# A change to a kernel

A Trainium2 kernel in Tile for eight cores. Each change is traced through the code before it is run; then its result is given, and at the end why.

## The inputs

From the reference program:

~~~python
kernel_name = 'mk_hybrid_d1_jaxref_r4_dce767'
_drawn_inputs = setup_float32
def setup_float32(seed: int=0):
    np.random.seed(seed)
    _w = jnp.asarray
    def _L0_attn_a_setup():
        import jax, jax.numpy as jnp
        import numpy as np
        B, L, D, H = (8, 1024, 256, 16)
        DK = D // H
        key = jax.random.key(0)
        x = jax.random.normal(key, (B, L, D), dtype=jnp.float32)
        return {'x': x}
    _L0_attn_a_in = _L0_attn_a_setup()
    def _L0_attn_b_setup():
        import jax, jax.numpy as jnp
        import numpy as np
        import math
        B, T, C = (4, 512, 256)
        H, DQK, DV = (16, 64, 64)
        key = jax.random.key(0)
        k1, k2, k3, k4, k5 = jax.random.split(key, 5)
        x_q = jax.random.normal(k1, (B, T, C), dtype=jnp.float32)
        w_q = jax.random.normal(k2, (H, DQK, C), dtype=jnp.float32) / math.sqrt(C)
        w_k = jax.random.normal(k3, (H, DQK, C), dtype=jnp.float32) / math.sqrt(C)
        w_v = jax.random.normal(k4, (H, DV, C), dtype=jnp.float32) / math.sqrt(C)
        w_o = jax.random.normal(k5, (DV * H, C), dtype=jnp.float32) / math.sqrt(C)
        return {'x_q': x_q, 'w_q': w_q, 'w_k': w_k, 'w_v': w_v, 'w_o': w_o}
    _L0_attn_b_in = _L0_attn_b_setup()
    def _L0_ffn_setup():
        import jax, jax.numpy as jnp
        import numpy as np
        NUM_EXPERTS = 8
        EXPERT_CAPACITY = 2.0
        DIM = 256
        HIDDEN_DIM = 1024
        key = jax.random.key(0)
        k_x, k_g, k_w1, k_w2 = jax.random.split(key, 4)
        n, t, d, f, e = (8, 256, DIM, HIDDEN_DIM, NUM_EXPERTS)
        x = jax.random.normal(k_x, (n, t, d), dtype=jnp.float32)
        gate_w = jax.random.normal(k_g, (e, d), dtype=jnp.float32) * 0.02
        w1 = jax.random.normal(k_w1, (e, d, f), dtype=jnp.float32) * 0.02
        w2 = jax.random.normal(k_w2, (e, f, d), dtype=jnp.float32) * 0.02
        return {'x': x, 'gate_w': gate_w, 'w1': w1, 'w2': w2}
    _L0_ffn_in = _L0_ffn_setup()
    _d = {'L0_attn_a_x': _L0_attn_a_in['x'], 'L0_attn_b_w_q': _L0_attn_b_in['w_q'], 'L0_attn_b_w_k': _L0_attn_b_in['w_k'], 'L0_attn_b_w_v': _L0_attn_b_in['w_v'], 'L0_attn_b_w_o': _L0_attn_b_in['w_o'], 'L0_ffn_gate_w': _L0_ffn_in['gate_w'], 'L0_ffn_w1': _L0_ffn_in['w1'], 'L0_ffn_w2': _L0_ffn_in['w2']}
    _x0 = _d['L0_attn_a_x']
    _d['L0_attn_a_x'] = jax.random.normal(jax.random.fold_in(jax.random.key(0), 1), (4, 1024, 256), dtype=_x0.dtype)
    del _x0
    return _d
def setup_float32(seed=0):
    import zlib
    import numpy as np
    out = dict(_drawn_inputs(seed))
    spreads = {}
    factors = {}
    for name, (base, spread) in spreads.items():
        noise = np.random.default_rng([zlib.crc32(name.encode()), seed]).standard_normal(out[name].shape)
        drawn = base * np.exp(spread * noise) if base else spread * noise
        out[name] = jnp.asarray(drawn.astype(out[name].dtype))
    for name, factor in factors.items():
        out[name] = (out[name] * factor).astype(out[name].dtype)
    return out
def setup_inputs():
    return {k: jnp.asarray(v).astype(jnp.bfloat16) for k, v in setup_float32(0).items()}
~~~

## The kernel

This version passes the check below.

~~~python
import numpy as np
from concourse import bass, mybir, masks
import concourse.tile as tile
from concourse.libnrt import (
    PhysicalAddress,
    get_dma_mask_from_physical,
    logical_to_physical_core_id,
)
F32 = mybir.dt.float32
BF16 = mybir.dt.bfloat16
I32 = mybir.dt.int32
ALU = mybir.AluOpType
ACTF = mybir.ActivationFunctionType
AX = mybir.AxisListType
POOL = mybir.EngineType.Pool
PI = float(np.pi)
GROUPS = [list(range(8))]
K = 256
NT = 8
NG = 16
ROUNDS = 5
def input_shard_spec():
    b = ("core_a", "core_b")
    return {
        "L0_attn_a_x": (b, None, None),
        "L0_attn_b_w_q": ("hbm", None, None),
        "L0_attn_b_w_k": ("hbm", None, None),
        "L0_attn_b_w_v": ("hbm", None, None),
        "L0_attn_b_w_o": ("hbm", None),
        "L0_ffn_w1": ("hbm", None, None),
        "L0_ffn_w2": ("hbm", None, None),
    }
def phys_of(logical, node_id_4):
    return logical_to_physical_core_id(logical, node_id_4 & 1, trn_type="TRN2")
class Kern:
    def __init__(self, tc, ins, outs):
        self.tc, self.nc, self.ins, self.out = tc, tc.nc, ins, outs[0]
    def send(self, transfers_of, dsts, srcs, count):
        tc = self.tc
        with tc.collective(replica_groups=GROUPS, shared_outs=dsts, sems=1, alternate_barrier_sems=True) as cc:
            for arm in tc.SwitchCoreId([POOL], n=256):
                lg = arm.logical
                rank, first = lg % 8, lg - lg % 8
                me = arm.pa.phys
                todo = transfers_of(rank)
                per = 16 // max(1, len(todo))
                taken, out = 0, []
                for to, dst, src in todo:
                    ph = phys_of(first + to, arm.node_id_4)
                    free = get_dma_mask_from_physical(me, ph) & ~taken
                    mine = [e for e in range(16) if free >> e & 1][:per]
                    assert len(mine) == per
                    m = sum(1 << e for e in mine)
                    taken |= m
                    pa = PhysicalAddress.from_phys(ph)
                    out.append(
                        bass.RemoteDMATransfer(
                            dma_engine_mask=m,
                            srcs=[src],
                            dsts=[bass.Dst(dst, rid=pa.rid, pnc=pa.pnc, write_sem=cc.sems[0].sem)],
                            alu_op=bass.HOSTGEN_ALU_COPY,
                        )
                    )
                if out:
                    cc.remote_dma_fused(out)
            cc.wait_inc(cc.sems[0], count, acquire=dsts)
    def rsqrt(self, out, var, n):
        nc = self.nc
        v = self.sm.tile([128, n], F32, name="rs_v")
        y = self.sm.tile([128, n], F32, name="rs_y")
        t = self.sm.tile([128, n], F32, name="rs_t")
        ib = self.sm.tile([128, n], I32, name="rs_i")
        nc.vector.tensor_scalar(out=v[:], in0=var, scalar1=1e-5, scalar2=None, op0=ALU.add)
        nc.vector.tensor_scalar(
            out=ib[:], in0=v[:].bitcast(I32), scalar1=-0.5, scalar2=float(0x5F3759DF),
            op0=ALU.mult, op1=ALU.add,
        )
        cur = ib[:].bitcast(F32)
        for it in range(3):
            nc.vector.tensor_tensor(out=t[:], in0=cur, in1=cur, op=ALU.mult)
            nc.vector.scalar_tensor_tensor(out=t[:], in0=t[:], scalar=-0.5, in1=v[:], op0=ALU.mult, op1=ALU.mult)
            dst = out if it == 2 else y[:]
            nc.vector.scalar_tensor_tensor(out=dst, in0=t[:], scalar=1.5, in1=cur, op0=ALU.add, op1=ALU.mult)
            cur = y[:]
    def layernorm(self, x, name):
        nc = self.nc
        st = self.sm.tile([128, NT, 6], F32, name="ln_st")
        mv = self.sm.tile([128, NT, 2], F32, name="ln_mv")
        rstd = self.sm.tile([128, NT], F32, name="ln_rstd")
        xn = self.act.tile([128, NT, 256], BF16, name=name, tag="xn")
        for b in range(NT):
            nc.vector.bn_stats(out=st[:, b, :], in_=x[:, b, :])
        for b in range(NT):
            nc.vector.bn_aggr(out=mv[:, b, :], in_=st[:, b, :])
        self.rsqrt(rstd[:], mv[:, :, 1], NT)
        for b in range(NT):
            nc.vector.tensor_scalar(
                out=xn[:, b, :], in0=x[:, b, :], scalar1=mv[:, b, 0:1], scalar2=rstd[:, b : b + 1],
                op0=ALU.subtract, op1=ALU.mult,
            )
        return xn
    def ps1(self, name, dtype=F32, shape=None):
        return self.psum.tile(shape or ([128, 512] if dtype == F32 else [128, 1024]), dtype, name=name, tag="one", bufs=4)
    def ps2(self, name, shape):
        return self.psum.tile(shape, F32, name=name, tag="two", bufs=2)
    def transposed(self, xn):
        nc = self.nc
        xt = self.act.tile([128, 2, 1024], BF16, name="xt", tag="xt")
        for c in range(2):
            ps = self.ps1("ps_xt", BF16)
            for b in range(NT):
                nc.tensor.transpose(ps[:, b * 128 : b * 128 + 128], xn[:, b, c * 128 : c * 128 + 128], self.ident[:])
            (nc.vector.tensor_copy if c == 0 else nc.scalar.copy)(xt[:, c, :], ps[:])
        return xt
    def setup(self):
        nc, ins = self.nc, self.ins
        cp = self.const
        self.x = cp.tile([128, NT, 256], BF16, name="x")
        xv = ins["L0_attn_a_x"][0, :, :].rearrange("(b p) d -> p b d", p=128)
        nc.sync.dma_start(out=self.x[:, 0:4, :], in_=xv[:, 0:4, :])
        nc.scalar.dma_start(out=self.x[:, 4:8, :], in_=xv[:, 4:8, :])
        half_sp = nc.sync.snap(nc.sync.partition_id() % 2)
        self.half_dve = nc.vector.snap(nc.vector.partition_id() % 2)
        self.xo = cp.tile([128, 4, 256], BF16, name="xo")
        nc.sync.dma_start(out=self.xo[:], in_=xv[:, bass.ds(half_sp * 4, 4), :])
        gw = ins["L0_ffn_gate_w"]
        self.gw = cp.tile([8, 256], BF16, name="gw")
        nc.sync.dma_start(out=self.gw[0:4, :], in_=gw[bass.ds(half_sp * 4, 4), :])
        nc.sync.dma_start(out=self.gw[4:8, :], in_=gw[bass.ds(4 - half_sp * 4, 4), :])
        self.wraw = self.act.tile([128, 3, 4, 256], BF16, name="wraw", tag="P")
        for i, n in enumerate(("q", "k", "v")):
            nc.sync.dma_start(
                out=self.wraw[:, i], in_=ins["L0_attn_b_w_" + n].rearrange("h d c -> (h d) c").rearrange("(a p) c -> p a c", p=128)
            )
        self.wo = cp.tile([128, 4, 256], BF16, name="wo")
        nc.sync.dma_start(out=self.wo[:], in_=ins["L0_attn_b_w_o"].rearrange("(a p) c -> p a c", p=128))
        self.w1 = cp.tile([128, 4, 2, 1024], BF16, name="w1")
        self.w2 = cp.tile([128, 4, 8, 256], BF16, name="w2")
        for e in range(4):
            nc.sync.dma_start(out=self.w1[:, e], in_=ins["L0_ffn_w1"][e, :, :].rearrange("(k p) f -> p k f", p=128))
            nc.sync.dma_start(out=self.w2[:, e], in_=ins["L0_ffn_w2"][e, :, :].rearrange("(k p) f -> p k f", p=128))
        self.ident = cp.tile([128, 128], BF16, name="ident")
        masks.make_identity(nc, self.ident[:])
        self.ones = cp.tile([128, 128], BF16, name="ones")
        nc.vector.memset(self.ones[:], 1.0)
        self.upper = cp.tile([128, 128], BF16, name="upper")
        nc.gpsimd.affine_select(
            out=self.upper[:], in_=self.ones[:], compare_op=ALU.is_ge, fill=0.0, base=0,
            pattern=[[1, 128]], channel_multiplier=-1,
        )
        it = cp.tile([128, 256], I32, name="iota_i")
        nc.gpsimd.iota(it[:], pattern=[[1, 256]], base=0, channel_multiplier=0)
        self.iota = cp.tile([128, 256], BF16, name="iota")
        nc.vector.tensor_copy(self.iota[:], it[:])
        self.g0 = cp.tile([128, NG], F32, name="g0")
        self.gw0 = cp.tile([128, NG], F32, name="gw0")
        for k in range(NG):
            nc.vector.memset(self.g0[:, k : k + 1], 0.0 if k == 0 else 2.0 ** (k - NG))
            nc.vector.memset(
                self.gw0[:, k : k + 1],
                2.0 ** (1 - NG) if k == 0 else (1.5 if k == NG - 1 else 2.0 ** (k - NG)),
            )
        self.gfrac = cp.tile([128, ROUNDS, NG], F32, name="gfrac")
        for r in range(ROUNDS):
            nc.vector.tensor_scalar(
                out=self.gfrac[:, r, :], in0=it[:, 0:NG], scalar1=float(NG) ** -(r + 1), scalar2=None, op0=ALU.mult
            )
        self.gT = cp.tile([128, 2, 8], BF16, name="gT")
        ps = self.ps1("ps_g", BF16)
        for c in range(2):
            nc.tensor.transpose(ps[:, c * 8 : c * 8 + 8], self.gw[:, c * 128 : c * 128 + 128], self.ident[0:8, 0:8])
        nc.vector.tensor_copy(self.gT[:], ps[:, 0:16].rearrange("p (c e) -> p c e", c=2))
        self.wT = cp.tile([128, 3, 2, 512], BF16, name="wT")
        for i in range(3):
            ps = self.ps1("ps_w", BF16)
            for c in range(2):
                for a in range(4):
                    nc.tensor.transpose(
                        ps[:, c * 512 + a * 128 : c * 512 + a * 128 + 128],
                        self.wraw[:, i, a, c * 128 : c * 128 + 128], self.ident[:],
                    )
            nc.scalar.copy(self.wT[:, i].rearrange("p c f -> p (c f)"), ps[:])
    def stage_a(self):
        nc, tc = self.nc, self.tc
        xn = self.layernorm(self.x, "xn_a")
        mp = self.sm.tile([128, 4, 16], F32, name="mp")
        nc.vector.tensor_reduce(
            out=mp[:], in_=xn[:, bass.ds(self.half_dve * 4, 4), :].rearrange("p b (h k) -> p b k h", k=16),
            axis=AX.X, op=ALU.add,
        )
        mall = self.const.tile([128, 8, 64], F32, name="mall")
        with tc.collective(replica_groups=GROUPS, shared_outs=[mall[:]], sems=1) as cc:
            inc = cc.remote_dma_broadcast_einops(
                mall[:], mp[:].rearrange("p b k -> p (b k)"), remote_sem=cc.sems[0], repeat="R p f -> S p R f"
            )
            cc.wait_inc(cc.sems[0], inc, acquire=[mall[:]])
        mv = mall[:].rearrange("p (b h) f -> p b h f", b=4)
        m2 = self.sm.tile([128, 2, 2, 64], F32, name="m2")
        nc.vector.tensor_tensor(out=m2[:], in0=mv[:, 0:2], in1=mv[:, 2:4], op=ALU.add)
        m1 = self.sm.tile([128, 2, 64], F32, name="m1")
        nc.vector.tensor_tensor(out=m1[:], in0=m2[:, 0], in1=m2[:, 1], op=ALU.add)
        mb = self.sm.tile([128, 128], BF16, name="mb")
        nc.vector.tensor_scalar(out=mb[:], in0=m1[:].rearrange("p h f -> p (h f)"), scalar1=1.0 / 64, scalar2=None, op0=ALU.mult)
        mo = self.sm.tile([128, 64], BF16, name="mo")
        nc.vector.tensor_copy(mo[:], mb[:, bass.ds(self.half_dve * 64, 64)])
        mT = self.act.tile([16, 12, 128], BF16, name="mT")
        for q in range(2):
            n = 8 if q == 0 else 4
            src = mb if q == 0 else mo
            ps = self.ps1("ps_m", BF16)
            for b in range(n):
                nc.tensor.transpose(ps[0:16, b * 128 : b * 128 + 128], src[:, b * 16 : b * 16 + 16], self.ident[:])
            nc.vector.tensor_copy(
                mT[:, q * 8 : q * 8 + n, :].rearrange("k b t -> k (b t)"), ps[0:16, 0 : n * 128]
            )
        ab = self.act.tile([128, 4, 1024], BF16, name="ab", tag="b8a")
        s2 = self.act.tile([128, 4, 1024], BF16, name="s2", tag="b8b")
        nmx = self.sm.tile([128, 4], F32, name="nmx")
        for i in range(4):
            ps = self.ps2("ps_ang", [128, 1024])
            for h in range(2):
                nc.tensor.matmul(
                    ps[:, h * 512 : h * 512 + 512], lhsT=mT[:, 8 + i, :],
                    rhs=mT[:, h * 4 : h * 4 + 4, :].rearrange("k b t -> k (b t)"), start=True, stop=True,
                )
            nc.vector.tensor_scalar(out=ab[:, i, :], in0=ps[:], scalar1=PI, scalar2=-PI, op0=ALU.min, op1=ALU.max)
        for i in range(4):
            nc.scalar.activation(out=ab[:, i, :], in_=ab[:, i, :], func=ACTF.Sin, scale=0.5)
        for i in range(4):
            nc.vector.tensor_tensor(out=s2[:, i, :], in0=ab[:, i, :], in1=ab[:, i, :], op=ALU.mult)
            nc.vector.tensor_reduce(out=nmx[:, i : i + 1], in_=s2[:, i, :], axis=AX.X, op=ALU.max, negate=True)
        es = self.sm.tile([128, 4], F32, name="es")
        ri = self.sm.tile([128, 4], F32, name="ri")
        eT = self.act.tile([128, 8, 512], BF16, name="eT", tag="b8c")
        for i in range(4):
            nc.scalar.activation(
                out=ab[:, i, :], in_=s2[:, i, :], func=ACTF.Exp, bias=nmx[:, i : i + 1], accum_out=es[:, i : i + 1]
            )
        nc.vector.reciprocal(ri[:], es[:])
        x1o = self.act.tile([128, 4, 256], BF16, name="x1o")
        for i in range(4):
            ps = self.ps1("ps_eT", BF16)
            for j in range(NT):
                nc.tensor.transpose(ps[:, j * 128 : j * 128 + 128], ab[:, i, j * 128 : j * 128 + 128], self.ident[:])
            (nc.vector.tensor_copy if i % 2 else nc.scalar.copy)(
                eT[:, :, i * 128 : i * 128 + 128], ps[:].rearrange("p (j t) -> p j t", j=8)
            )
            po = self.ps1("ps_o")
            for j in range(NT):
                nc.tensor.matmul(
                    po[:, 0:256], lhsT=eT[:, j, i * 128 : i * 128 + 128], rhs=xn[:, j, :], start=j == 0, stop=j == NT - 1
                )
            nc.vector.scalar_tensor_tensor(
                out=x1o[:, i, :], in0=po[:, 0:256], scalar=ri[:, i : i + 1], in1=self.xo[:, i, :], op0=ALU.mult, op1=ALU.add
            )
        x1 = self.act.tile([128, NT, 256], BF16, name="x1")
        def plan(rank):
            h = rank % 2
            dst = x1[:, h * 4 : h * 4 + 4, :]
            return [(rank, dst, x1o[:]), (rank ^ 1, dst, x1o[:])]
        self.send(plan, [x1[:]], [x1o[:]], 16)
        return x1
    def ffn(self, xr, lay):
        nc = self.nc
        xn = self.layernorm(xr, "xn_f%d" % lay)
        xt = self.transposed(xn)
        ps = self.ps1("ps_sc")
        for b in range(NT):
            for c in range(2):
                nc.tensor.matmul(
                    ps[:, b * 8 : b * 8 + 8], lhsT=xt[:, c, b * 128 : b * 128 + 128], rhs=self.gT[:, c, :],
                    start=c == 0, stop=c == 1,
                )
        sc = ps[:, 0:64].rearrange("p (b e) -> p b e", e=8)
        mx = self.sm.tile([128, NT], F32, name="g_mx")
        d = self.sm.tile([128, NT, 8], F32, name="g_d")
        sm = self.sm.tile([128, NT], F32, name="g_sm")
        p = self.sm.tile([128, NT, 4], F32, name="g_p")
        nc.vector.tensor_reduce(out=mx[:], in_=sc, axis=AX.X, op=ALU.max)
        nc.vector.tensor_tensor(out=d[:], in0=sc, in1=mx[:].unsqueeze(2).to_broadcast([128, NT, 8]), op=ALU.subtract)
        nc.scalar.activation(out=d[:], in_=d[:], func=ACTF.Exp)
        nc.vector.tensor_reduce(out=sm[:], in_=d[:], axis=AX.X, op=ALU.add)
        nc.vector.reciprocal(sm[:], sm[:])
        nc.vector.tensor_tensor(
            out=p[:], in0=d[:, :, 0:4], in1=sm[:].unsqueeze(2).to_broadcast([128, NT, 4]), op=ALU.mult
        )
        lo = self.sm.tile([128, 4], F32, name="s_lo")
        w0 = self.sm.tile([128, 4], F32, name="s_w0")
        thr = self.sm.tile([128, 4, NG], F32, name="s_thr")
        gr = self.sm.tile([128, ROUNDS, 4, NG], F32, name="s_gr")
        tmp = self.sm.tile([128, 4, NG], F32, name="s_tmp")
        mk = self.sm.tile([128, NT, 4, NG], BF16, name="s_mk")
        pbc = p[:].unsqueeze(3).to_broadcast([128, NT, 4, NG])
        def count(thr_ap):
            for h in range(1):
                nc.vector.tensor_tensor(
                    out=mk[:].rearrange("p b e k -> p b (e k)").rearrange("p b (e k) -> p b e k", e=4),
                    in0=pbc, in1=thr_ap.unsqueeze(1).to_broadcast([128, NT, 4, NG]), op=ALU.is_ge,
                )
            pc = self.ps1("ps_cnt")
            for b in range(NT):
                nc.tensor.matmul(
                    pc[:, 0:64], lhsT=self.ones[:], rhs=mk[:, b].rearrange("p e k -> p (e k)"),
                    start=b == 0, stop=b == NT - 1,
                )
            return pc[:, 0:64].rearrange("p (e k) -> p e k", k=NG)
        g0 = self.g0[:].unsqueeze(1).to_broadcast([128, 4, NG])
        cnt = count(g0)
        nc.vector.scalar_tensor_tensor(out=tmp[:], in0=cnt, scalar=K - 0.5, in1=g0, op0=ALU.is_ge, op1=ALU.mult)
        nc.vector.tensor_reduce(out=lo[:], in_=tmp[:], axis=AX.X, op=ALU.max)
        nc.vector.scalar_tensor_tensor(
            out=tmp[:], in0=cnt, scalar=K - 0.5, in1=self.gw0[:].unsqueeze(1).to_broadcast([128, 4, NG]),
            op0=ALU.is_ge, op1=ALU.mult,
        )
        nc.vector.tensor_reduce(out=w0[:], in_=tmp[:], axis=AX.X, op=ALU.max)
        for e in range(4):
            nc.vector.tensor_scalar(
                out=gr[:, :, e, :], in0=self.gfrac[:], scalar1=w0[:, e : e + 1], scalar2=None, op0=ALU.mult
            )
        for r in range(ROUNDS):
            nc.vector.tensor_tensor(
                out=thr[:], in0=gr[:, r], in1=lo[:].unsqueeze(2).to_broadcast([128, 4, NG]), op=ALU.add
            )
            cnt = count(thr[:])
            nc.vector.scalar_tensor_tensor(out=tmp[:], in0=cnt, scalar=K - 0.5, in1=thr[:], op0=ALU.is_ge, op1=ALU.mult)
            nc.vector.tensor_reduce(out=lo[:], in_=tmp[:], axis=AX.X, op=ALU.max)
        hi = self.sm.tile([128, 4], F32, name="s_hi")
        nc.vector.scalar_tensor_tensor(
            out=hi[:], in0=w0[:], scalar=float(NG) ** -ROUNDS, in1=lo[:], op0=ALU.mult, op1=ALU.add
        )
        m8 = self.sm.tile([128, NT, 8], BF16, name="s_m8")
        bc = lambda a: a.unsqueeze(1).to_broadcast([128, NT, 4])
        nc.vector.tensor_tensor(out=m8[:, :, 0:4], in0=p[:], in1=bc(hi[:]), op=ALU.is_ge)
        nc.vector.tensor_tensor(out=m8[:, :, 4:8], in0=p[:], in1=bc(lo[:]), op=ALU.is_ge)
        nc.vector.tensor_tensor(out=m8[:, :, 4:8], in0=m8[:, :, 4:8], in1=m8[:, :, 0:4], op=ALU.subtract)
        pcs = self.ps1("ps_cs")
        m8f = m8[:].rearrange("p b e -> p (b e)")
        nc.tensor.matmul(pcs[:, 0:64], lhsT=self.upper[:], rhs=m8f, start=True, stop=False, skip_group_check=True)
        for s in range(1, NT):
            nc.tensor.matmul(
                pcs[:, s * 8 : 64], lhsT=self.ones[:], rhs=m8f[:, 0 : 64 - s * 8], start=False, stop=s == NT - 1,
                skip_group_check=True,
            )
        png = self.ps1("ps_ng")
        for b in range(NT):
            nc.tensor.matmul(png[:, 0:4], lhsT=self.ones[:], rhs=m8[:, b, 0:4], start=b == 0, stop=b == NT - 1)
        R = self.sm.tile([128, 4], F32, name="s_R")
        nc.vector.tensor_scalar(out=R[:], in0=png[:, 0:4], scalar1=-1.0, scalar2=float(K), op0=ALU.mult, op1=ALU.add)
        cs = pcs[:, 0:64].rearrange("p (b e) -> p b e", e=8)
        sl = self.sm.tile([128, NT, 4], F32, name="s_sl")
        kp = self.sm.tile([128, NT, 4], F32, name="s_kp")
        nc.vector.tensor_tensor(out=sl[:], in0=cs[:, :, 4:8], in1=bc(R[:]), op=ALU.min)
        nc.vector.tensor_tensor(out=sl[:], in0=sl[:], in1=cs[:, :, 0:4], op=ALU.add)
        nc.vector.tensor_tensor(out=kp[:], in0=cs[:, :, 4:8], in1=bc(R[:]), op=ALU.is_le)
        nc.vector.tensor_tensor(out=kp[:], in0=kp[:], in1=m8[:, :, 4:8], op=ALU.mult)
        nc.vector.tensor_tensor(out=kp[:], in0=kp[:], in1=m8[:, :, 0:4], op=ALU.add)
        nc.vector.tensor_tensor(out=sl[:], in0=sl[:], in1=kp[:], op=ALU.mult)
        nc.vector.tensor_scalar(out=sl[:], in0=sl[:], scalar1=-1.0, scalar2=None, op0=ALU.add)
        P = self.act.tile([128, NT, 4, K], BF16, name="P", tag="P")
        for b in range(NT):
            for e in range(4):
                nc.vector.tensor_scalar(
                    out=P[:, b, e, :], in0=self.iota[:], scalar1=sl[:, b, e : e + 1], scalar2=None, op0=ALU.is_equal
                )
        xin = self.act.tile([128, 2, 4, K], BF16, name="xin", tag="xin")
        for ep in range(2):
            for c in range(2):
                ps = self.ps1("ps_gx")
                for b in range(NT):
                    nc.tensor.matmul(
                        ps[:], lhsT=xn[:, b, c * 128 : c * 128 + 128],
                        rhs=P[:, b, ep * 2 : ep * 2 + 2, :].rearrange("p e s -> p (e s)"), start=b == 0, stop=b == NT - 1,
                    )
                (nc.vector.tensor_copy if c else nc.scalar.copy)(
                    xin[:, c, ep * 2 : ep * 2 + 2, :].rearrange("p e s -> p (e s)"), ps[:]
                )
        G = self.act.tile([128, NT, 4, K], BF16, name="G", tag="G")
        for e in range(4):
            for b in range(NT):
                nc.vector.tensor_scalar(
                    out=G[:, b, e, :], in0=self.iota[:], scalar1=sl[:, b, e : e + 1], scalar2=p[:, b, e : e + 1],
                    op0=ALU.is_equal, op1=ALU.mult,
                )
        GT = self.act.tile([128, 4, 2, 1024], BF16, name="GT", tag="GT")
        h2 = self.act.tile([128, 4, 2, 256], BF16, name="h2", tag="h2")
        for e in range(4):
            hT = self.act.tile([128, 8, K], BF16, name="hT", tag="hT", bufs=2)
            for f2 in range(4):
                ps = self.ps1("ps_h")
                for f in (2 * f2, 2 * f2 + 1):
                    for c in range(2):
                        nc.tensor.matmul(
                            ps[:, (f % 2) * K : (f % 2) * K + K], lhsT=self.w1[:, e, c, f * 128 : f * 128 + 128],
                            rhs=xin[:, c, e, :], start=c == 0, stop=c == 1,
                        )
                nc.scalar.activation(
                    out=hT[:, 2 * f2 : 2 * f2 + 2, :].rearrange("p f s -> p (f s)"), in_=ps[:], func=ACTF.Gelu
                )
            ps = self.ps1("ps_h2")
            for s in range(2):
                for f in range(8):
                    nc.tensor.matmul(
                        ps[:, s * 256 : s * 256 + 256], lhsT=hT[:, f, s * 128 : s * 128 + 128], rhs=self.w2[:, e, f, :],
                        start=f == 0, stop=f == 7,
                    )
            nc.vector.tensor_copy(h2[:, e].rearrange("p s d -> p (s d)"), ps[:])
            for s in range(2):
                ps = self.ps1("ps_gt", BF16)
                for b in range(NT):
                    nc.tensor.transpose(
                        ps[:, b * 128 : b * 128 + 128], G[:, b, e, s * 128 : s * 128 + 128], self.ident[:]
                    )
                nc.vector.tensor_copy(GT[:, e, s, :], ps[:])
        yb = self.act.tile([128, NT, 256], BF16, name="yb", tag="yb")
        xy = self.act.tile([128, NT, 256], F32, name="xy", tag="xy")
        for b2 in range(4):
            ps = self.ps1("ps_y")
            for b in (2 * b2, 2 * b2 + 1):
                n = 0
                for e in range(4):
                    for s in range(2):
                        nc.tensor.matmul(
                            ps[:, (b % 2) * 256 : (b % 2) * 256 + 256], lhsT=GT[:, e, s, b * 128 : b * 128 + 128],
                            rhs=h2[:, e, s, :], start=n == 0, stop=n == 7,
                        )
                        n += 1
            psv = ps[:].rearrange("p (b d) -> p b d", b=2)
            nc.scalar.copy(yb[:, 2 * b2 : 2 * b2 + 2, :], psv)
            nc.vector.tensor_tensor(out=xy[:, 2 * b2 : 2 * b2 + 2, :], in0=psv, in1=xr[:, 2 * b2 : 2 * b2 + 2, :], op=ALU.add)
        return yb, xy
    def pair_sum(self, yb, xy, name):
        nc = self.nc
        yp = self.act.tile([128, NT, 256], BF16, name=name + "_p", tag="yp")
        self.send(lambda r: [(r ^ 1, yp[:], yb[:])], [yp[:]], [yb[:]], 16)
        x = self.act.tile([128, NT, 256], F32, name=name, tag="xres")
        nc.vector.tensor_tensor(out=x[:], in0=xy[:], in1=yp[:], op=ALU.add)
        return x
    def attention(self, xr):
        nc = self.nc
        xn = self.layernorm(xr, "xn_b")
        xt = self.transposed(xn)
        qT = self.act.tile([128, 4, 1024], BF16, name="qT", tag="b8a")
        kT = self.act.tile([128, 4, 1024], BF16, name="kT", tag="b8b")
        v = self.act.tile([128, NT, 8, 65], BF16, name="v", tag="G")
        nc.gpsimd.memset(v[:, :, :, 64:65], 1.0)
        for i, t in ((0, qT), (1, kT)):
            for a in range(4):
                for h in range(2):
                    ps = self.ps1("ps_qk")
                    for c in range(2):
                        nc.tensor.matmul(
                            ps[:], lhsT=self.wT[:, i, c, a * 128 : a * 128 + 128], rhs=xt[:, c, h * 512 : h * 512 + 512],
                            start=c == 0, stop=c == 1,
                        )
                    (nc.vector.tensor_copy if i else nc.scalar.copy)(t[:, a, h * 512 : h * 512 + 512], ps[:])
        for b in range(NT):
            ps = self.ps1("ps_v")
            for c in range(2):
                nc.tensor.matmul(
                    ps[:], lhsT=xt[:, c, b * 128 : b * 128 + 128], rhs=self.wT[:, 2, c, :], start=c == 0, stop=c == 1
                )
            nc.vector.tensor_copy(v[:, b, :, 0:64], ps[:].rearrange("p (h d) -> p h d", h=8))
        y = self.act.tile([128, NT, 512], BF16, name="y_at", tag="b8c")
        yT = self.act.tile([128, 4, 1024], BF16, name="yT_at", tag="GT")
        ob = self.act.tile([128, NT, 256], BF16, name="ob", tag="yb")
        xy = self.act.tile([128, NT, 256], F32, name="xy_at", tag="xy")
        for th in range(2):
            for hp in range(4):
                py = [self.ps1("ps_ya"), self.ps1("ps_yb")]
                nsb = 4 * th + 4
                for sb in range(nsb):
                    t0 = max(sb * 128, th * 512)
                    w = th * 512 + 512 - t0
                    ps = self.ps2("ps_s", [128, 2, 512])
                    for u in range(2):
                        r = slice(u * 64, u * 64 + 64)
                        nc.tensor.matmul(
                            ps[:, u, 0:w], lhsT=kT[r, hp, sb * 128 : sb * 128 + 128], rhs=qT[r, hp, t0 : t0 + w],
                            start=True, stop=True,
                        )
                    E = self.act.tile([128, 2, 512], BF16, name="E", tag="E", bufs=4)
                    nc.scalar.activation(out=E[:, :, 0:w], in_=ps[:, :, 0:w], func=ACTF.Exp, scale=0.125)
                    if sb * 128 >= th * 512:
                        nc.vector.tensor_tensor(
                            out=E[:, :, 0:128], in0=E[:, :, 0:128],
                            in1=self.upper[:].unsqueeze(1).to_broadcast([128, 2, 128]), op=ALU.mult,
                        )
                    for u in range(2):
                        for tb in range(max(sb, 4 * th), 4 * th + 4):
                            o = (tb - 4 * th) * 65
                            nc.tensor.matmul(
                                py[u][:, o : o + 65], lhsT=E[:, u, tb * 128 - t0 : tb * 128 - t0 + 128],
                                rhs=v[:, sb, hp * 2 + u, :], start=sb == 0 and tb == 4 * th, stop=sb == nsb - 1,
                                skip_group_check=True,
                            )
                for u in range(2):
                    pv = py[u][:, 0:260].rearrange("p (b d) -> p b d", d=65)
                    rc = self.sm.tile([128, 4], F32, name="a_rc")
                    nc.vector.reciprocal(rc[:], pv[:, :, 64])
                    h = hp * 2 + u
                    nc.vector.tensor_tensor(
                        out=y[:, 4 * th : 4 * th + 4, h * 64 : h * 64 + 64], in0=pv[:, :, 0:64],
                        in1=rc[:].unsqueeze(2).to_broadcast([128, 4, 64]), op=ALU.mult,
                    )
            for a in range(4):
                ps = self.ps1("ps_yT", BF16)
                for b in range(4):
                    nc.tensor.transpose(
                        ps[:, b * 128 : b * 128 + 128], y[:, 4 * th + b, a * 128 : a * 128 + 128], self.ident[:]
                    )
                nc.vector.tensor_copy(yT[:, a, th * 512 : th * 512 + 512], ps[:, 0:512])
            for b2 in range(2 * th, 2 * th + 2):
                ps = self.ps1("ps_wo")
                for b in (2 * b2, 2 * b2 + 1):
                    for a in range(4):
                        nc.tensor.matmul(
                            ps[:, (b % 2) * 256 : (b % 2) * 256 + 256], lhsT=yT[:, a, b * 128 : b * 128 + 128],
                            rhs=self.wo[:, a, :], start=a == 0, stop=a == 3,
                        )
                psv = ps[:].rearrange("p (b d) -> p b d", b=2)
                nc.scalar.copy(ob[:, 2 * b2 : 2 * b2 + 2, :], psv)
                nc.vector.tensor_tensor(out=xy[:, 2 * b2 : 2 * b2 + 2, :], in0=psv, in1=xr[:, 2 * b2 : 2 * b2 + 2, :], op=ALU.add)
        return ob, xy
    def finish(self, yb, xy):
        nc = self.nc
        yp = self.act.tile([128, 4, 256], BF16, name="yp_f")
        def plan(rank):
            h = (rank ^ 1) % 2
            return [(rank ^ 1, yp[:], yb[:, 4 * h : 4 * h + 4, :])]
        self.send(plan, [yp[:]], [yb[:]], 16)
        fo = self.act.tile([128, 4, 256], BF16, name="fo")
        nc.vector.tensor_tensor(
            out=fo[:], in0=xy[:, bass.ds(self.half_dve * 4, 4), :], in1=yp[:], op=ALU.add
        )
        fin = self.act.tile([128, 8, 4, 256], BF16, name="fin", tag="P")
        with self.tc.collective(replica_groups=GROUPS, shared_outs=[fin[:]], sems=1) as cc:
            inc = cc.remote_dma_broadcast_einops(
                fin[:].rearrange("p r b d -> p r (b d)"), fo[:].rearrange("p b d -> p (b d)"),
                remote_sem=cc.sems[0], repeat="R p f -> S p R f",
            )
            cc.wait_inc(cc.sems[0], inc, acquire=[fin[:]])
        ov = self.out.rearrange("n (h b p) d -> p n h b d", p=128, h=2)
        for r in range(8):
            (nc.sync if r % 2 else nc.scalar).dma_start(out=ov[:, r // 2, r % 2], in_=fin[:, r])
    def run(self):
        tc, nc = self.tc, self.nc
        with (
            tc.sbuf_pool(name="const", bufs=1) as self.const,
            tc.sbuf_pool(name="act", bufs=1) as self.act,
            tc.sbuf_pool(name="sm", bufs=2) as self.sm,
            tc.psum_pool(name="psum", bufs=1) as self.psum,
        ):
            self.setup()
            x1 = self.stage_a()
            x2 = self.pair_sum(*self.ffn(x1, 0), "x2")
            x3 = self.pair_sum(*self.attention(x2), "x3")
            self.finish(*self.ffn(x3, 1))
def kernel(tc, ins, outs):
    Kern(tc, ins, outs).run()
~~~

## The check

Each version is built for the chip and then run in the instruction-level simulator with its race detector on. The run must end, and the outputs must be finite and agree with the reference within bounds. A version can fail by a data race, a semaphore race, a deadlock, NaN or inf, wrong values, a read of memory that it has not written, or a refusal by the build. The simulator fills memory that was never written with NaN and refuses most reads of bytes that still belong to an earlier tile. Tile gives a tile its slot at its first write; tiles of one tag take their slots in the order in which the code first writes them, while other ready work may be reordered; a deadlock over slots is found when the kernel is built.

## Change 1, to the kernel above

~~~diff
--- before.py
+++ after.py
@@ -49,7 +49,6 @@
                     ph = phys_of(first + to, arm.node_id_4)
                     free = get_dma_mask_from_physical(me, ph) & ~taken
                     mine = [e for e in range(16) if free >> e & 1][:per]
-                    assert len(mine) == per
                     m = sum(1 << e for e in mine)
                     taken |= m
                     pa = PhysicalAddress.from_phys(ph)
@@ -63,7 +62,11 @@
                     )
                 if out:
                     cc.remote_dma_fused(out)
-            cc.wait_inc(cc.sems[0], count, acquire=dsts)
+                n = count(rank) if callable(count) else 0
+                if n:
+                    cc.wait_inc(cc.sems[0], n, acquire=dsts)
+            if not callable(count):
+                cc.wait_inc(cc.sems[0], count, acquire=dsts)
     def rsqrt(self, out, var, n):
         nc = self.nc
         v = self.sm.tile([128, n], F32, name="rs_v")
@@ -127,18 +130,6 @@
         self.gw = cp.tile([8, 256], BF16, name="gw")
         nc.sync.dma_start(out=self.gw[0:4, :], in_=gw[bass.ds(half_sp * 4, 4), :])
         nc.sync.dma_start(out=self.gw[4:8, :], in_=gw[bass.ds(4 - half_sp * 4, 4), :])
-        self.wraw = self.act.tile([128, 3, 4, 256], BF16, name="wraw", tag="P")
-        for i, n in enumerate(("q", "k", "v")):
-            nc.sync.dma_start(
-                out=self.wraw[:, i], in_=ins["L0_attn_b_w_" + n].rearrange("h d c -> (h d) c").rearrange("(a p) c -> p a c", p=128)
-            )
-        self.wo = cp.tile([128, 4, 256], BF16, name="wo")
-        nc.sync.dma_start(out=self.wo[:], in_=ins["L0_attn_b_w_o"].rearrange("(a p) c -> p a c", p=128))
-        self.w1 = cp.tile([128, 4, 2, 1024], BF16, name="w1")
-        self.w2 = cp.tile([128, 4, 8, 256], BF16, name="w2")
-        for e in range(4):
-            nc.sync.dma_start(out=self.w1[:, e], in_=ins["L0_ffn_w1"][e, :, :].rearrange("(k p) f -> p k f", p=128))
-            nc.sync.dma_start(out=self.w2[:, e], in_=ins["L0_ffn_w2"][e, :, :].rearrange("(k p) f -> p k f", p=128))
         self.ident = cp.tile([128, 128], BF16, name="ident")
         masks.make_identity(nc, self.ident[:])
         self.ones = cp.tile([128, 128], BF16, name="ones")
@@ -152,24 +143,38 @@
         nc.gpsimd.iota(it[:], pattern=[[1, 256]], base=0, channel_multiplier=0)
         self.iota = cp.tile([128, 256], BF16, name="iota")
         nc.vector.tensor_copy(self.iota[:], it[:])
-        self.g0 = cp.tile([128, NG], F32, name="g0")
-        self.gw0 = cp.tile([128, NG], F32, name="gw0")
-        for k in range(NG):
-            nc.vector.memset(self.g0[:, k : k + 1], 0.0 if k == 0 else 2.0 ** (k - NG))
-            nc.vector.memset(
-                self.gw0[:, k : k + 1],
-                2.0 ** (1 - NG) if k == 0 else (1.5 if k == NG - 1 else 2.0 ** (k - NG)),
-            )
-        self.gfrac = cp.tile([128, ROUNDS, NG], F32, name="gfrac")
+        self.gfrac = cp.tile([128, ROUNDS, 4, NG], F32, name="gfrac")
         for r in range(ROUNDS):
             nc.vector.tensor_scalar(
-                out=self.gfrac[:, r, :], in0=it[:, 0:NG], scalar1=float(NG) ** -(r + 1), scalar2=None, op0=ALU.mult
+                out=self.gfrac[:, r], in0=it[:, 0:NG].unsqueeze(1).to_broadcast([128, 4, NG]),
+                scalar1=float(NG) ** -(r + 1), scalar2=None, op0=ALU.mult,
             )
         self.gT = cp.tile([128, 2, 8], BF16, name="gT")
         ps = self.ps1("ps_g", BF16)
         for c in range(2):
             nc.tensor.transpose(ps[:, c * 8 : c * 8 + 8], self.gw[:, c * 128 : c * 128 + 128], self.ident[0:8, 0:8])
         nc.vector.tensor_copy(self.gT[:], ps[:, 0:16].rearrange("p (c e) -> p c e", c=2))
+    def load_weights(self, after):
+        nc, ins, cp = self.nc, self.ins, self.const
+        self.wraw = self.act.tile([128, 3, 4, 256], BF16, name="wraw", tag="P")
+        self.wo = cp.tile([128, 4, 256], BF16, name="wo")
+        self.w1 = cp.tile([128, 4, 2, 1024], BF16, name="w1")
+        self.w2 = cp.tile([128, 4, 8, 256], BF16, name="w2")
+        q = nc.sync
+        def load(dst, first, src):
+            nc.gpsimd.tensor_copy(first, after)
+            q.dma_start(out=dst, in_=src)
+        for i, n in enumerate(("q", "k", "v")):
+            load(
+                self.wraw[:, i], self.wraw[:, i, 0, 0:1],
+                ins["L0_attn_b_w_" + n].rearrange("h d c -> (h d) c").rearrange("(a p) c -> p a c", p=128),
+            )
+        for e in range(4):
+            load(self.w1[:, e], self.w1[:, e, 0, 0:1], ins["L0_ffn_w1"][e, :, :].rearrange("(k p) f -> p k f", p=128))
+            load(self.w2[:, e], self.w2[:, e, 0, 0:1], ins["L0_ffn_w2"][e, :, :].rearrange("(k p) f -> p k f", p=128))
+        load(self.wo[:], self.wo[:, 0, 0:1], ins["L0_attn_b_w_o"].rearrange("(a p) c -> p a c", p=128))
+    def transpose_weights(self):
+        nc, cp = self.nc, self.const
         self.wT = cp.tile([128, 3, 2, 512], BF16, name="wT")
         for i in range(3):
             ps = self.ps1("ps_w", BF16)
@@ -194,6 +199,7 @@
                 mall[:], mp[:].rearrange("p b k -> p (b k)"), remote_sem=cc.sems[0], repeat="R p f -> S p R f"
             )
             cc.wait_inc(cc.sems[0], inc, acquire=[mall[:]])
+        self.load_weights(mall[:, 0, 0:1])
         mv = mall[:].rearrange("p (b h) f -> p b h f", b=4)
         m2 = self.sm.tile([128, 2, 2, 64], F32, name="m2")
         nc.vector.tensor_tensor(out=m2[:], in0=mv[:, 0:2], in1=mv[:, 2:4], op=ALU.add)
@@ -253,6 +259,7 @@
             nc.vector.scalar_tensor_tensor(
                 out=x1o[:, i, :], in0=po[:, 0:256], scalar=ri[:, i : i + 1], in1=self.xo[:, i, :], op0=ALU.mult, op1=ALU.add
             )
+        self.transpose_weights()
         x1 = self.act.tile([128, NT, 256], BF16, name="x1")
         def plan(rank):
             h = rank % 2
@@ -260,7 +267,7 @@
             return [(rank, dst, x1o[:]), (rank ^ 1, dst, x1o[:])]
         self.send(plan, [x1[:]], [x1o[:]], 16)
         return x1
-    def ffn(self, xr, lay):
+    def ffn(self, xr, lay, chunk_done=None):
         nc = self.nc
         xn = self.layernorm(xr, "xn_f%d" % lay)
         xt = self.transposed(xn)
@@ -285,9 +292,7 @@
             out=p[:], in0=d[:, :, 0:4], in1=sm[:].unsqueeze(2).to_broadcast([128, NT, 4]), op=ALU.mult
         )
         lo = self.sm.tile([128, 4], F32, name="s_lo")
-        w0 = self.sm.tile([128, 4], F32, name="s_w0")
         thr = self.sm.tile([128, 4, NG], F32, name="s_thr")
-        gr = self.sm.tile([128, ROUNDS, 4, NG], F32, name="s_gr")
         tmp = self.sm.tile([128, 4, NG], F32, name="s_tmp")
         mk = self.sm.tile([128, NT, 4, NG], BF16, name="s_mk")
         pbc = p[:].unsqueeze(3).to_broadcast([128, NT, 4, NG])
@@ -304,30 +309,17 @@
                     start=b == 0, stop=b == NT - 1,
                 )
             return pc[:, 0:64].rearrange("p (e k) -> p e k", k=NG)
-        g0 = self.g0[:].unsqueeze(1).to_broadcast([128, 4, NG])
-        cnt = count(g0)
-        nc.vector.scalar_tensor_tensor(out=tmp[:], in0=cnt, scalar=K - 0.5, in1=g0, op0=ALU.is_ge, op1=ALU.mult)
-        nc.vector.tensor_reduce(out=lo[:], in_=tmp[:], axis=AX.X, op=ALU.max)
-        nc.vector.scalar_tensor_tensor(
-            out=tmp[:], in0=cnt, scalar=K - 0.5, in1=self.gw0[:].unsqueeze(1).to_broadcast([128, 4, NG]),
-            op0=ALU.is_ge, op1=ALU.mult,
-        )
-        nc.vector.tensor_reduce(out=w0[:], in_=tmp[:], axis=AX.X, op=ALU.max)
-        for e in range(4):
-            nc.vector.tensor_scalar(
-                out=gr[:, :, e, :], in0=self.gfrac[:], scalar1=w0[:, e : e + 1], scalar2=None, op0=ALU.mult
-            )
         for r in range(ROUNDS):
-            nc.vector.tensor_tensor(
-                out=thr[:], in0=gr[:, r], in1=lo[:].unsqueeze(2).to_broadcast([128, 4, NG]), op=ALU.add
-            )
-            cnt = count(thr[:])
-            nc.vector.scalar_tensor_tensor(out=tmp[:], in0=cnt, scalar=K - 0.5, in1=thr[:], op0=ALU.is_ge, op1=ALU.mult)
+            if r:
+                nc.vector.tensor_tensor(
+                    out=thr[:], in0=self.gfrac[:, r], in1=lo[:].unsqueeze(2).to_broadcast([128, 4, NG]), op=ALU.add
+                )
+            th = thr[:] if r else self.gfrac[:, 0]
+            cnt = count(th)
+            nc.vector.scalar_tensor_tensor(out=tmp[:], in0=cnt, scalar=K - 0.5, in1=th, op0=ALU.is_ge, op1=ALU.mult)
             nc.vector.tensor_reduce(out=lo[:], in_=tmp[:], axis=AX.X, op=ALU.max)
         hi = self.sm.tile([128, 4], F32, name="s_hi")
-        nc.vector.scalar_tensor_tensor(
-            out=hi[:], in0=w0[:], scalar=float(NG) ** -ROUNDS, in1=lo[:], op0=ALU.mult, op1=ALU.add
-        )
+        nc.vector.tensor_scalar(out=hi[:], in0=lo[:], scalar1=float(NG) ** -ROUNDS, scalar2=None, op0=ALU.add)
         m8 = self.sm.tile([128, NT, 8], BF16, name="s_m8")
         bc = lambda a: a.unsqueeze(1).to_broadcast([128, NT, 4])
         nc.vector.tensor_tensor(out=m8[:, :, 0:4], in0=p[:], in1=bc(hi[:]), op=ALU.is_ge)
@@ -427,6 +419,8 @@
             psv = ps[:].rearrange("p (b d) -> p b d", b=2)
             nc.scalar.copy(yb[:, 2 * b2 : 2 * b2 + 2, :], psv)
             nc.vector.tensor_tensor(out=xy[:, 2 * b2 : 2 * b2 + 2, :], in0=psv, in1=xr[:, 2 * b2 : 2 * b2 + 2, :], op=ALU.add)
+            if chunk_done and b2 % 2:
+                chunk_done(b2 // 2, yb, xy)
         return yb, xy
     def pair_sum(self, yb, xy, name):
         nc = self.nc
@@ -521,27 +515,25 @@
                 nc.scalar.copy(ob[:, 2 * b2 : 2 * b2 + 2, :], psv)
                 nc.vector.tensor_tensor(out=xy[:, 2 * b2 : 2 * b2 + 2, :], in0=psv, in1=xr[:, 2 * b2 : 2 * b2 + 2, :], op=ALU.add)
         return ob, xy
-    def finish(self, yb, xy):
-        nc = self.nc
-        yp = self.act.tile([128, 4, 256], BF16, name="yp_f")
+    def finish_chunk(self, c, yb, xy):
+        nc = self.nc
+        yp = self.act.tile([128, 2, 256], BF16, name="yp_f", tag="yp_f", bufs=2)
+        fo = self.act.tile([128, 2, 256], BF16, name="fo", tag="fo", bufs=2)
+        fin = self.act.tile([128, 8, 2, 256], BF16, name="fin", tag="G" if c else "P")
+        b0 = 4 * c
         def plan(rank):
             h = (rank ^ 1) % 2
-            return [(rank ^ 1, yp[:], yb[:, 4 * h : 4 * h + 4, :])]
-        self.send(plan, [yp[:]], [yb[:]], 16)
-        fo = self.act.tile([128, 4, 256], BF16, name="fo")
+            return [(rank ^ 1, yp[:], yb[:, b0 + 2 * h : b0 + 2 * h + 2, :])]
+        self.send(plan, [yp[:]], [yb[:, b0 : b0 + 4, :]], 16)
         nc.vector.tensor_tensor(
-            out=fo[:], in0=xy[:, bass.ds(self.half_dve * 4, 4), :], in1=yp[:], op=ALU.add
+            out=fo[:], in0=xy[:, bass.ds(self.half_dve * 2 + b0, 2), :], in1=yp[:], op=ALU.add
         )
-        fin = self.act.tile([128, 8, 4, 256], BF16, name="fin", tag="P")
-        with self.tc.collective(replica_groups=GROUPS, shared_outs=[fin[:]], sems=1) as cc:
-            inc = cc.remote_dma_broadcast_einops(
-                fin[:].rearrange("p r b d -> p r (b d)"), fo[:].rearrange("p b d -> p (b d)"),
-                remote_sem=cc.sems[0], repeat="R p f -> S p R f",
-            )
-            cc.wait_inc(cc.sems[0], inc, acquire=[fin[:]])
-        ov = self.out.rearrange("n (h b p) d -> p n h b d", p=128, h=2)
+        self.send(
+            lambda r: [(0, fin[:, r], fo[:])], [fin[:]], [fo[:]], lambda r: 96 if r == 0 else 0
+        )
+        ov = self.out.rearrange("n (c h b p) d -> p c n h b d", p=128, h=2, c=2)
         for r in range(8):
-            (nc.sync if r % 2 else nc.scalar).dma_start(out=ov[:, r // 2, r % 2], in_=fin[:, r])
+            (nc.sync if r % 2 else nc.scalar).dma_start(out=ov[:, c, r // 2, r % 2], in_=fin[:, r])
     def run(self):
         tc, nc = self.tc, self.nc
         with (
@@ -554,6 +546,6 @@
             x1 = self.stage_a()
             x2 = self.pair_sum(*self.ffn(x1, 0), "x2")
             x3 = self.pair_sum(*self.attention(x2), "x3")
-            self.finish(*self.ffn(x3, 1))
+            self.ffn(x3, 1, self.finish_chunk)
 def kernel(tc, ins, outs):
     Kern(tc, ins, outs).run()
~~~

### Trace

1. The diff, hunk by hunk.
- `send`: the assert on mask width goes; a callable `count` puts the wait inside the switch arm, and only where `count(rank)` is nonzero.
- `setup`: weight loads move out; `g0` and `gw0` go; `gfrac` becomes `[128, 5, 4, 16]`.
- `load_weights`: new; Pool copies one column, then SP loads. `wraw` keeps tag `"P"`.
- `transpose_weights`: moved to after the loop that makes `x1o`.
- `ffn`: `w0` and `gr` go; the search starts from `gfrac[:, 0]`; a `chunk_done` hook is added.
- `finish_chunk`: two calls; `yp_f` and `fo` with two slots; `fin` of `[128, 8, 2, 256]` in tag `"P"`, then `"G"`; the broadcast is replaced by a send to rank 0.
- `run`: passes the hook.

2. The weight loads. Are the operands legal and ordered? `nc.gpsimd.tensor_copy(first, after)` reads `mall[:, 0, 0:1]`, F32 `[128,1]` in SBUF, and writes a BF16 `[128,1]` column such as `self.w1[:, e, 0, 0:1]`. No PSUM is involved. `q.dma_start(out=dst, ...)` then overwrites the same column, a write after write on one tile that Tile orders. `mall` was acquired by `cc.wait_inc(cc.sems[0], inc, acquire=[mall[:]])` before that. All of w1 and w2 is loaded for e = 0..3, and `wo` and `wraw` too, so each byte is written by a DMA before `ffn` or `transpose_weights` reads it.

3. Tag P. Its order is `wraw`, `P` of layer 0, `P` of layer 1, `fin` of chunk 0. The readers of `wraw` are the transposes in `transpose_weights`, written before `ffn` makes `P`. No later tile must be written for those transposes to run, apart from a `"one"` bank, which cycles over 4 slots with its reader `nc.scalar.copy` directly after. `wT` is first read in `attention`. No cycle arises here.

4. The threshold search. Round 0: `gfrac[:, 0]` holds j/16, j = 0..15, in all four experts, since `it[:, 0:NG]` is broadcast. At j = 0 the count is 1024, above 255.5, so `lo` always gets a valid value. Probabilities are at most about 1, so [lo, lo + 1/16) brackets the 256th value. Round 1 adds j/256, a middle round r = 2 adds j/4096, and round 4 adds j/16^5. Every threshold is a multiple of 2^-20 below 1 and exact in F32. `hi` is lo + 2^-20. Does the coarser step break selection? The gate logits have a spread near 0.32, so p clusters near 1/8 with a spread of some hundredths; 1024 values give roughly 0.01 neighbours in a bin of 1e-6. Members of the bin are taken in index order through `kp`, so a rare swap moves one token near the threshold. Exactly 256 slots are still filled. `th` has shape `[128,4,16]` in both branches, which suits `unsqueeze(1).to_broadcast`. `thr` is written for r ≥ 1 before use.

5. Chunk indices. `chunk_done` fires at b2 = 1 (c = 0) and b2 = 3 (c = 1). At c = 0, yb blocks 0..3 have been written by b2 = 0 and 1. Rank 0 sends `yb[:, 2:4]` to rank 1; rank 1 sends `yb[:, 0:2]` to rank 0. Rank 1 adds `xy` blocks 2..3, rank 0 blocks 0..1. For c = 1 the base is 4. The output view `(c h b p)` gives token c·512 + h·256 + b·128 + p, which matches block 4c + 2h + b. The layout is right.

6. Slots for the last stage. `fin` takes 8·2·256·2 = 8192 bytes; `P` and `G` each take 8·4·256·2 = 16384, so both tags have room. `P` was last read by the `ps_gx` matmuls, `G` by the `ps_gt` transposes, both earlier than the `ps_y` loop. Two slots for `yp_f` and `fo` of 1024 bytes each equal the old 2048 per tile. The collective is entered by all ranks as before.

7. The count 96. With one transfer `per` is 16; without the assert a narrower mask can pass. Two 8-engine transfers met a count of 16 in `stage_a`, so one increment comes per engine. Eight full masks would give 128. Ninety-six would fit four senders with 16 engines and four with 8. Can it be proved? The mask function's result is not printed, and the Trainium skill does not give the mask for remote pairs, so 96 is neither confirmed nor refuted.

8. Who writes `fin` on each core? The plan is `[(0, fin[:, r], fo[:])]`: rank 0 sends `fin[:, 0]` to rank 0, rank 3 sends into `fin[:, 3]` of rank 0, rank 7 into `fin[:, 7]` of rank 0. No transfer names a destination other than 0. So on ranks 1 to 7 not one byte of `fin` is written. The wait is `96 if r == 0 else 0`, so those ranks do not wait either.

9. Who reads it? `for r in range(8): ... dma_start(out=ov[:, c, r // 2, r % 2], in_=fin[:, r])` stands outside any switch on the core, so all eight cores read all of `fin` and write their `out`. The old `remote_dma_broadcast_einops` with `repeat="R p f -> S p R f"` filled every core's `fin`; that writer is gone. `shared_outs=[fin[:]]` names the tile as an output of the collective, but moves no bytes by itself. On rank 1, chunk 0, the bytes in the slot are those of the selection tile `P` (0 and 1 values); chunk 1 reads those of `G`.

10. Could the read be harmless because only rank 0's output counts? The lines that collect the outputs are not printed. The read itself still takes place on seven cores, and it is of bytes left by an earlier tile, which the simulator refuses regardless of who uses the result.

11. Weighing. The weight move, search, chunk layout and slots hold. The count of 96 remains open, and a wrong value would show as a hang or an early read. The read of `fin` on ranks 1 to 7 happens on every schedule: its only writer targets rank 0 and the bytes belong to `P`. The forecast is a refused stale read at the first output DMA of chunk 0 on a core other than 0, with a remaining chance of a pass if those bytes are treated as handed over by the collective and only rank 0 is compared.

Verdict before the run: it reads memory that it has not written, or goes out of bounds (chance of passing: 24 in 100).

### Result

The version read memory that it had not written, or went out of bounds.

~~~text
concourse.bass_interp.WorkerFailure: Worker process crashed during simulation: 2 (exit code 1), 3 (exit code 1), 4 (exit code 1), 5 (exit code 1), 6 (exit code 1), 7 (exit code 1), 8 (exit code 1)
Worker 2 raised RuntimeError: Attempt to read data for sbuf tensor fin_3300 (id: 196) accessed memory that's potentially conflicting with
- P_2897 (line 351, id: 183)
(The other workers' errors are in this exception's `raised`, and on stderr.)
~~~

## Trying a fix

Steps 8 and 9 found it: `fin_3300` (id 196) is chunk 0's `fin`, and `P_2897` (id 183) the layer 1 `P` under it. Workers 2 to 8 are likely ranks 1 to 7. Every core's `fin` needs a writer; the broadcast supplies it for both chunks.

~~~diff
--- before.py
+++ after.py
@@ -529,7 +529,10 @@
             out=fo[:], in0=xy[:, bass.ds(self.half_dve * 2 + b0, 2), :], in1=yp[:], op=ALU.add
         )
-        self.send(
-            lambda r: [(0, fin[:, r], fo[:])], [fin[:]], [fo[:]], lambda r: 96 if r == 0 else 0
-        )
+        with self.tc.collective(replica_groups=GROUPS, shared_outs=[fin[:]], sems=1) as cc:
+            inc = cc.remote_dma_broadcast_einops(
+                fin[:].rearrange("p r b d -> p r (b d)"), fo[:].rearrange("p b d -> p (b d)"),
+                remote_sem=cc.sems[0], repeat="R p f -> S p R f",
+            )
+            cc.wait_inc(cc.sems[0], inc, acquire=[fin[:]])
         ov = self.out.rearrange("n (c h b p) d -> p c n h b d", p=128, h=2, c=2)
         for r in range(8):
~~~

Each of eight senders now fills its slice of `fin` on every core, and the output DMAs wait for the count the broadcast returns, so the unproved 96 goes too. Both chunks share the lines. New is a broadcast between two sends that use alternating barrier semaphores, a possible semaphore race. The coarser threshold search is compared for the first time. The slots already fit, and the restored call passed before, so a pass is likely. Chance of passing: 83 in 100.

The patched version passed the check.

The pass confirms that the patch cures the fault in both chunks, though the patched version was not run on a chip. It also clears the coarser search. "Every core's `fin` needs a writer" is true only where `fin` is read: confining the output DMAs to rank 0 was another place to mend, if rank 0's output suffices. The patch gives up the send to rank 0 alone, and leaves the callable `count` in `send` unused.

## Why change 1 failed

The rule that bytes of an earlier tile may not be read is the checker's; that ranks 1 to 7 had no writer is in the code. Before the change `remote_dma_broadcast_einops` filled `fin` on every core, which protected the same output loop.

On a chip (not run) seven cores would store old bytes of `P` and `G` to their `out`; whether those outputs are used, or share memory with rank 0's, is not printed.

The trace in hindsight. Step 8 found the missing writer and step 9 the readers on all cores. Step 4's "roughly 0.01 neighbours in a bin of 1e-6" rests on an estimated spread and holds as an order of magnitude: 1024 values spread evenly over 0.05 give about 0.02, and a bell curve of standard deviation 0.04 gives about 0.008 at its upper quartile, where the 256th value lies. Step 8 is false at "so those ranks do not wait either": a read after the join of the arms waits for the largest count announced in any arm, here 96, and on ranks 1 to 7 the join itself pads the count up to it. That wait brings no bytes, so the missing writer stands. Step 7 left 96 open because the mask function is not printed; the patched version no longer uses that count, so its pass leaves 96 open too. The last step's doubt, that the collective might hand over the bytes, is settled by the message. Step 10 rightly left output collection open.

To carry over. When a broadcast to all cores becomes a send to one, list which cores still read the destination tile, and check that each such read is confined to the core that is written.
